# The second expert product in the mixture-of-experts half: block-diagonal staging of the inner activations, full-array matmuls, and the new evacuation of their PSUM banks

A Trainium2 kernel in raw Bass, reviewed for correctness before it was run.

## The reference

~~~python
import numpy as np
import jax
import jax.numpy as jnp
def _softmax(x, axis=-1):
    return jax.nn.softmax(x, axis=axis)
def _gelu(x):
    return jax.nn.gelu(x, approximate=True)
def _silu(x):
    return jax.nn.silu(x)
def _sigmoid(x):
    return jax.nn.sigmoid(x)
def _layernorm(x, axis=-1, eps=1e-05):
    m = jnp.mean(x, axis=axis, keepdims=True)
    v = jnp.var(x, axis=axis, keepdims=True)
    return (x - m) / jnp.sqrt(v + eps)
def _scatter_add(tgt, idx, src, axis=0):
    return tgt.at[idx].add(src)
def _segment_sum(src, seg, n):
    return jax.ops.segment_sum(src, seg, n)
kernel_name = 'mk_seq_preln_d1_jaxref_r4_55715e'
def setup_inputs(seed: int=0):
    np.random.seed(seed)
    _w = jnp.asarray
    def _L0_attn_setup():
        import jax, jax.numpy as jnp
        import numpy as np
        from jax import lax
        L, B, T, C, F = (4, 4, 512, 256, 1024)
        EPS = 1e-05
        def layernorm(x, w, b):
            m = jnp.mean(x, axis=-1, keepdims=True)
            v = jnp.var(x, axis=-1, keepdims=True)
            return (x - m) * lax.rsqrt(v + EPS) * w + b
        def time_shift(x):
            return jnp.pad(x, ((0, 0), (1, 0), (0, 0)))[:, :-1]
        def wkv(time_decay, time_first, k, v):
            w = -jnp.exp(time_decay)
            u = time_first
            kt = jnp.swapaxes(k, 0, 1)
            vt = jnp.swapaxes(v, 0, 1)
            Bn, Cn = (k.shape[0], k.shape[2])
            init = (jnp.zeros((Bn, Cn), k.dtype), jnp.zeros((Bn, Cn), k.dtype), jnp.full((Bn, Cn), -1e+38, k.dtype))
            def step(carry, kv):
                aa, bb, pp = carry
                kk, vv = kv
                ww = u + kk
                qq = jnp.maximum(pp, ww)
                e1 = jnp.exp(pp - qq)
                e2 = jnp.exp(ww - qq)
                out = (e1 * aa + e2 * vv) / (e1 * bb + e2)
                ww2 = pp + w
                qq2 = jnp.maximum(ww2, kk)
                e1b = jnp.exp(ww2 - qq2)
                e2b = jnp.exp(kk - qq2)
                return ((e1b * aa + e2b * vv, e1b * bb + e2b, qq2), out)
            _, out = lax.scan(step, init, (kt, vt))
            return jnp.swapaxes(out, 0, 1)
        key = jax.random.key(seed)
        ks = jax.random.split(key, 16)
        s = 0.02
        d = {}
        d['x'] = jax.random.normal(ks[0], (B, T, C), jnp.float32)
        d['ln0_w'] = jnp.ones((C,), jnp.float32)
        d['ln0_b'] = jnp.zeros((C,), jnp.float32)
        d['ln1_w'] = jnp.ones((L, C), jnp.float32)
        d['ln1_b'] = jnp.zeros((L, C), jnp.float32)
        d['ln2_w'] = jnp.ones((L, C), jnp.float32)
        d['ln2_b'] = jnp.zeros((L, C), jnp.float32)
        d['time_decay'] = jax.random.normal(ks[1], (L, C), jnp.float32) * 0.5
        d['time_first'] = jax.random.normal(ks[2], (L, C), jnp.float32) * 0.5 + jnp.float32(np.log(0.3))
        d['tmk'] = jax.random.uniform(ks[3], (L, C), jnp.float32)
        d['tmv'] = jax.random.uniform(ks[4], (L, C), jnp.float32)
        d['tmr'] = jax.random.uniform(ks[5], (L, C), jnp.float32)
        d['Wk'] = jax.random.normal(ks[6], (L, C, C), jnp.float32) * s
        d['Wv'] = jax.random.normal(ks[7], (L, C, C), jnp.float32) * s
        d['Wr'] = jax.random.normal(ks[8], (L, C, C), jnp.float32) * s
        d['Wo'] = jax.random.normal(ks[9], (L, C, C), jnp.float32) * s
        d['cmk'] = jax.random.uniform(ks[10], (L, C), jnp.float32)
        d['cmr'] = jax.random.uniform(ks[11], (L, C), jnp.float32)
        d['Wck'] = jax.random.normal(ks[12], (L, F, C), jnp.float32) * s
        d['Wcv'] = jax.random.normal(ks[13], (L, C, F), jnp.float32) * s
        d['Wcr'] = jax.random.normal(ks[14], (L, C, C), jnp.float32) * s
        return d
    _L0_attn_in = _L0_attn_setup()
    def _L0_ffn_setup():
        import jax, jax.numpy as jnp
        import numpy as np
        DM, NEXPERTS, SETS, ESIZE = (256, 32, 4, 32)
        B, S = (2, 2048)
        key = jax.random.key(seed)
        ks = jax.random.split(key, 7)
        sc = 0.02
        return {'x': jax.random.normal(ks[0], (B, S, DM), jnp.float32), 'Wc': jax.random.normal(ks[1], (DM, NEXPERTS, SETS), jnp.float32) * sc, 'bc': jax.random.normal(ks[2], (NEXPERTS, SETS), jnp.float32) * sc, 'W1': jax.random.normal(ks[3], (NEXPERTS, SETS, DM, ESIZE), jnp.float32) * sc, 'b1': jax.random.normal(ks[4], (NEXPERTS, SETS, ESIZE), jnp.float32) * sc, 'W2': jax.random.normal(ks[5], (NEXPERTS, SETS, DM, ESIZE), jnp.float32) * sc, 'b2': jax.random.normal(ks[6], (NEXPERTS, SETS, DM), jnp.float32) * sc}
    _L0_ffn_in = _L0_ffn_setup()
    _d = {'L0_attn_x': _L0_attn_in['x'], 'L0_attn_ln0_w': _L0_attn_in['ln0_w'], 'L0_attn_ln0_b': _L0_attn_in['ln0_b'], 'L0_attn_ln1_w': _L0_attn_in['ln1_w'], 'L0_attn_ln1_b': _L0_attn_in['ln1_b'], 'L0_attn_ln2_w': _L0_attn_in['ln2_w'], 'L0_attn_ln2_b': _L0_attn_in['ln2_b'], 'L0_attn_time_decay': _L0_attn_in['time_decay'], 'L0_attn_time_first': _L0_attn_in['time_first'], 'L0_attn_tmk': _L0_attn_in['tmk'], 'L0_attn_tmv': _L0_attn_in['tmv'], 'L0_attn_tmr': _L0_attn_in['tmr'], 'L0_attn_Wk': _L0_attn_in['Wk'], 'L0_attn_Wv': _L0_attn_in['Wv'], 'L0_attn_Wr': _L0_attn_in['Wr'], 'L0_attn_Wo': _L0_attn_in['Wo'], 'L0_attn_cmk': _L0_attn_in['cmk'], 'L0_attn_cmr': _L0_attn_in['cmr'], 'L0_attn_Wck': _L0_attn_in['Wck'], 'L0_attn_Wcv': _L0_attn_in['Wcv'], 'L0_attn_Wcr': _L0_attn_in['Wcr'], 'L0_ffn_Wc': _L0_ffn_in['Wc'], 'L0_ffn_bc': _L0_ffn_in['bc'], 'L0_ffn_W1': _L0_ffn_in['W1'], 'L0_ffn_b1': _L0_ffn_in['b1'], 'L0_ffn_W2': _L0_ffn_in['W2'], 'L0_ffn_b2': _L0_ffn_in['b2']}
    _x0 = _d['L0_attn_x']
    _d['L0_attn_x'] = jax.random.normal(jax.random.fold_in(jax.random.key(seed), 1), (16, 512, 256), dtype=_x0.dtype)
    del _x0
    return _d
def reference(L0_attn_x, L0_attn_ln0_w, L0_attn_ln0_b, L0_attn_ln1_w, L0_attn_ln1_b, L0_attn_ln2_w, L0_attn_ln2_b, L0_attn_time_decay, L0_attn_time_first, L0_attn_tmk, L0_attn_tmv, L0_attn_tmr, L0_attn_Wk, L0_attn_Wv, L0_attn_Wr, L0_attn_Wo, L0_attn_cmk, L0_attn_cmr, L0_attn_Wck, L0_attn_Wcv, L0_attn_Wcr, L0_ffn_Wc, L0_ffn_bc, L0_ffn_W1, L0_ffn_b1, L0_ffn_W2, L0_ffn_b2):
    def _L0_attn_ref(x, ln0_w, ln0_b, ln1_w, ln1_b, ln2_w, ln2_b, time_decay, time_first, tmk, tmv, tmr, Wk, Wv, Wr, Wo, cmk, cmr, Wck, Wcv, Wcr):
        import jax, jax.numpy as jnp
        import numpy as np
        from jax import lax
        L, B, T, C, F = (4, 4, 512, 256, 1024)
        EPS = 1e-05
        def layernorm(x, w, b):
            m = jnp.mean(x, axis=-1, keepdims=True)
            v = jnp.var(x, axis=-1, keepdims=True)
            return (x - m) * lax.rsqrt(v + EPS) * w + b
        def time_shift(x):
            return jnp.pad(x, ((0, 0), (1, 0), (0, 0)))[:, :-1]
        def wkv(time_decay, time_first, k, v):
            w = -jnp.exp(time_decay)
            u = time_first
            kt = jnp.swapaxes(k, 0, 1)
            vt = jnp.swapaxes(v, 0, 1)
            Bn, Cn = (k.shape[0], k.shape[2])
            init = (jnp.zeros((Bn, Cn), k.dtype), jnp.zeros((Bn, Cn), k.dtype), jnp.full((Bn, Cn), -1e+38, k.dtype))
            def step(carry, kv):
                aa, bb, pp = carry
                kk, vv = kv
                ww = u + kk
                qq = jnp.maximum(pp, ww)
                e1 = jnp.exp(pp - qq)
                e2 = jnp.exp(ww - qq)
                out = (e1 * aa + e2 * vv) / (e1 * bb + e2)
                ww2 = pp + w
                qq2 = jnp.maximum(ww2, kk)
                e1b = jnp.exp(ww2 - qq2)
                e2b = jnp.exp(kk - qq2)
                return ((e1b * aa + e2b * vv, e1b * bb + e2b, qq2), out)
            _, out = lax.scan(step, init, (kt, vt))
            return jnp.swapaxes(out, 0, 1)
        x = layernorm(x, ln0_w, ln0_b)
        for l in range(L):
            h = layernorm(x, ln1_w[l], ln1_b[l])
            hh = time_shift(h)
            xk = h * tmk[l] + hh * (1 - tmk[l])
            xv = h * tmv[l] + hh * (1 - tmv[l])
            xr = h * tmr[l] + hh * (1 - tmr[l])
            k = jnp.einsum('btc,oc->bto', xk, Wk[l])
            v = jnp.einsum('btc,oc->bto', xv, Wv[l])
            sr = jax.nn.sigmoid(jnp.einsum('btc,oc->bto', xr, Wr[l]))
            rwkv = sr * wkv(time_decay[l], time_first[l], k, v)
            x = x + jnp.einsum('bto,co->btc', rwkv, Wo[l])
            h = layernorm(x, ln2_w[l], ln2_b[l])
            hh = time_shift(h)
            xk = h * cmk[l] + hh * (1 - cmk[l])
            xr = h * cmr[l] + hh * (1 - cmr[l])
            kf = jnp.einsum('btc,fc->btf', xk, Wck[l])
            kf = jnp.square(jax.nn.relu(kf))
            kv = jnp.einsum('btf,cf->btc', kf, Wcv[l])
            x = x + jax.nn.sigmoid(jnp.einsum('btc,oc->bto', xr, Wcr[l])) * kv
        return x
    def _L0_ffn_ref(x, Wc, bc, W1, b1, W2, b2):
        import jax, jax.numpy as jnp
        import numpy as np
        DM, NEXPERTS, SETS, ESIZE = (256, 32, 4, 32)
        B, S = (2, 2048)
        b, s, d = x.shape
        g = Wc.shape[1]
        grouped = x.reshape(b, s // g, g, d)
        logits = jnp.einsum('bntd,des->bntes', grouped, Wc) + bc
        tie = jnp.linspace(0.0, 1e-06, g, dtype=x.dtype).reshape(-1, 1, 1)
        logits = logits + tie
        perm = (logits == jnp.max(logits, axis=-3, keepdims=True)).astype(x.dtype)
        permuted = jnp.einsum('bntd,bntes->bnesd', grouped, perm)
        inner = jax.nn.relu(jnp.einsum('bnesd,esdf->bnesf', permuted, W1) + b1)
        result_permuted = jnp.einsum('bnesf,esdf->bnesd', inner, W2) + b2
        result = jnp.einsum('bnesd,bntes->bntd', result_permuted, perm)
        return result.reshape(b, s, d)
    x = L0_attn_x
    x = x + _L0_attn_ref(_layernorm(x, axis=-1), L0_attn_ln0_w, L0_attn_ln0_b, L0_attn_ln1_w, L0_attn_ln1_b, L0_attn_ln2_w, L0_attn_ln2_b, L0_attn_time_decay, L0_attn_time_first, L0_attn_tmk, L0_attn_tmv, L0_attn_tmr, L0_attn_Wk, L0_attn_Wv, L0_attn_Wr, L0_attn_Wo, L0_attn_cmk, L0_attn_cmr, L0_attn_Wck, L0_attn_Wcv, L0_attn_Wcr)
    x = x + _L0_ffn_ref(_layernorm(x, axis=-1), L0_ffn_Wc, L0_ffn_bc, L0_ffn_W1, L0_ffn_b1, L0_ffn_W2, L0_ffn_b2)
    return x
_drawn_inputs = setup_inputs
def setup_inputs(seed=0):
    import zlib
    import numpy as np
    out = dict(_drawn_inputs(seed))
    spreads = {'L0_attn_ln0_w': (1.0, 0.2),
     'L0_attn_ln0_b': (0.0, 0.1),
     'L0_attn_ln1_w': (1.0, 0.6),
     'L0_attn_ln1_b': (0.0, 0.8),
     'L0_attn_ln2_w': (1.0, 0.6),
     'L0_attn_ln2_b': (0.0, 0.8)}
    factors = {'L0_attn_time_decay': 7.362,
     'L0_attn_time_first': 8.0,
     'L0_attn_tmk': 8.0,
     'L0_attn_tmv': 5.827,
     'L0_attn_tmr': 8.0,
     'L0_attn_Wk': 8.0,
     'L0_attn_Wr': 8.0,
     'L0_attn_cmk': 3.485,
     'L0_attn_cmr': 8.0,
     'L0_attn_Wcr': 8.0,
     'L0_ffn_W1': 2.719,
     'L0_ffn_b1': 47.852,
     'L0_ffn_b2': 2.882}
    for name, (base, spread) in spreads.items():
        noise = np.random.default_rng([zlib.crc32(name.encode()), seed]).standard_normal(out[name].shape)
        drawn = base * np.exp(spread * noise) if base else spread * noise
        out[name] = jnp.asarray(drawn.astype(out[name].dtype))
    for name, factor in factors.items():
        out[name] = (out[name] * factor).astype(out[name].dtype)
    return out
~~~

## The kernel before

This version passed the check below.

Parts that the change does not touch are left out, as marked.

~~~python
import concourse.bass as bass
from concourse import mybir
from contextlib import ExitStack
F32 = mybir.dt.float32
F32R = mybir.dt.float32r
ALU = mybir.AluOpType
ACT = mybir.ActivationFunctionType
AX = mybir.AxisListType
P = 128
SEQS, T, C, F = 16, 512, 256, 1024
LAYERS = 4
CB, FB, TT = C // P, F // P, T // P
STEPS = LAYERS * SEQS
EPS = 1e-5
NEG = -1e38
(LN1W, LN1B, LN2W, LN2B, DECAY, FIRST, TMK, TMV, TMR, CMK, CMR) = range(11)
NPAR = 11
SLOTS = 5
PASSES = ((0, 0), (0, 1), (1, 0))
G = 32
E_, S_, EF = 32, 4, 32
ES = E_ * S_
CHUNKS = 2
CH = SEQS // CHUNKS
NG = CH * T // G
GT = P // G
OCT = 8
# ... lines 28 to 32 left out
def rwkv_moe(nc, x_in, ln0, par_in, kvr_in, wo_in, wck_in, wcr_in, wcv_in, ident_in,
             wc_in, bctie_in, w1_in, b1_in, w2_in, b2_in, out):
    outer = ExitStack()
    with outer:
        ident = outer.enter_context(nc.sbuf_tensor("ident", [P, P], F32))
        eps_pow = outer.enter_context(nc.sbuf_tensor("eps_pow", [P, TT], F32))
        x_mem = nc.dram_tensor("x_mem", (SEQS, T, C), F32, kind="Internal").ap()
        layers(nc, ident, eps_pow, x_mem, x_in, ln0, ident_in, par_in, kvr_in, wo_in, wck_in, wcr_in, wcv_in)
        experts(nc, ident, eps_pow, x_mem, x_in, wc_in, bctie_in, w1_in, b1_in, w2_in, b2_in, out)
def layers(nc, ident, eps_pow, x_mem, x_in, ln0, ident_in, par_in, kvr_in, wo_in, wck_in, wcr_in, wcv_in):
    ctx = ExitStack()
    with ctx:
        def sb(name, shape):
            return ctx.enter_context(nc.sbuf_tensor(name, shape, F32))
        def halves(name, shape):
            return [ctx.enter_context(nc.sbuf_tensor(name + end, shape, F32R)) for end in ("_hi", "_lo")]
        def sem(name):
            return ctx.enter_context(nc.semaphore(name))
        U = [P, CB, T]
# ... lines 52 to 80 left out
        pairs = [ctx.enter_context(nc.psum_tensor(f"pair{a}", [P, 2, 512], F32)) for a in range(4)]
# ... lines 82 to 114 left out
        def pipeline(engine, step):
            step(0, True)
            step(1, True, 0)
            step(2, True)
            with engine.Fori(3, SEQS - 2) as i:
                step(i, True)
            with engine.Fori(SEQS - 2, SEQS + 1) as i:
                step(i, False)
# ... lines 123 to 136 left out
        def _(sp):
# ... lines 138 to 181 left out
            gate_weights(0)
            step(0, True)
            step(1, True, 0)
            step(2, True)
            with sp.Fori(3, SEQS - 2) as i:
                step(i, True)
            step(SEQS - 2, False)
            step(SEQS - 1, False)
# ... lines 190 to 298 left out
        def _(act):
            def affine(pair, a, n, ready):
# ... lines 301 to 307 left out
                for cb in range(CB):
                    last = act.activation(h[a][:, cb, 1:], pair[:, cb, :], ACT.Identity,
                                          bias=col(bi, n, cb), scale=col(wi, n, cb))
                last.then_inc(ready, 1)
# ... lines 312 to 319 left out
            def kf_high(m, j):
# ... lines 321 to 323 left out
                act.activation(kf[0][:, 2 * j:2 * j + 2, :].rearrange("p a b -> p (a b)"), whole[:, j % 2, :],
                               ACT.Identity).then_inc(kf_hi, 1)
            def weights_high(w, k, l, used):
                act.wait_ge(w_staged, 32 * l + 16 * k + 16)
                if later(l):
                    act.wait_ge(used, (SEQS if k else 4 * SEQS) * l)
                act.activation(w[0][:].rearrange("p a b -> p (a b)"), whole[:].rearrange("p a b -> p (a b)"),
                               ACT.Identity).then_inc(w_hi, 1)
            def step(i, first, l=None):
                now, prev, nxt = inside(i), inside(i - 1), inside(i + 1)
                if now:
                    act.wait_ge(k_done, i + 1)
                    if prev:
                        act.wait_ge(rw_ready, i)
                    act.activation(k_sb[:], pairs[0][:], ACT.Identity).then_inc(k_copied, 1)
                    act.wait_ge(v_done, i + 1)
                    act.activation(v_sb[:], pairs[1][:], ACT.Identity).then_inc(v_copied, 1)
                if prev:
                    affine(pairs[2], 1, i - 1, hs[1])
# ... lines 343 to 353 left out
                if prev:
                    act.wait_ge(mixed2, 2 * i)
                    if later(i - 1):
                        act.wait_ge(ck_done, 4 * i - 4)
                    act.activation(xk2h[0][:], xk2[:], ACT.Identity).then_inc(xk2_hi, 1)
                if now:
                    act.wait_ge(r_done, i + 1)
# ... lines 361 to 441 left out
        def _(dve):
# ... lines 443 to 491 left out
            def step(i, first, l=None):
# ... lines 493 to 507 left out
                    normalise(1, i - 1, rows(1))
                if now:
                    dve.wait_ge(pp_ready, i + 1)
                    for cb in range(CB):
                        last = dve.scalar_tensor_tensor(nd[:, cb, :], k_sb[:, cb, :], col(FIRST, i, cb), pp[:, cb, 0:T],
                                                        ALU.add, ALU.subtract)
                    last.then_inc(nd_ready, 1)
                if nxt:
                    if not first:
                        held(dve, spare[:], x_loaded, 16 * (i + 1) + 16)
                    else:
                        held(dve, spare[:], x_first, i + 2)
                    norm_stats(0, i + 1)
                if now:
                    dve.wait_ge(nd_ready, i + 1)
                    dve.tensor_scalar(e12[:, 0], nd[:], -1.0, 0.0, ALU.mult, ALU.min).then_inc(e12_arg, 1)
                    dve.tensor_scalar(e12[:, 1], nd[:], 0.0, None, ALU.min).then_inc(e12_arg, 1)
                if nxt:
                    normalise(0, i + 1, rows(0))
                if l is not None:
                    weights_low(wck_w, 0, l)
                if prev:
                    dve.wait_ge(ds_[1], i)
                    if later(i - 1):
                        dve.wait_ge(cr_done, i - 1)
                    mix(xr2, 1, CMR, i - 1, mixed2)
                    mix(xk2, 1, CMK, i - 1, mixed2)
                if now:
                    dve.wait_ge(e1b_ready, i + 1)
                    dve.wait_ge(e2b_ready, i + 1)
                    for cb in range(CB):
                        last = dve.tensor_tensor_scan(bb[:, cb, 1:], e1b[:, cb, :], e2b[:, cb, :], 0.0, ALU.mult, ALU.add)
                    last.then_inc(states, 1)
                    dve.wait_ge(ev_ready, i + 1)
                    for cb in range(CB):
                        last = dve.tensor_tensor_scan(aa[:, cb, 1:], e1b[:, cb, :], nd[:, cb, :], 0.0, ALU.mult, ALU.add)
                    last.then_inc(states, 1)
                    dve.wait_ge(e12_ready, i + 1)
                    dve.wait_ge(states, 2 * i + 2)
                    dve.tensor_tensor(m1[:], aa[:, :, 0:T], e12[:, 0], ALU.mult).then_inc(m1_ready, 1)
                    dve.tensor_tensor(e12[:, 0], bb[:, :, 0:T], e12[:, 0], ALU.mult).then_inc(m3_ready, 1)
                    dve.wait_ge(m1_ready, i + 1)
                    dve.wait_ge(m2_ready, i + 1)
                    dve.tensor_tensor(m1[:], m1[:], v_sb[:], ALU.add).then_inc(num_ready, 1)
                    dve.wait_ge(m3_ready, i + 1)
                    dve.tensor_tensor(e12[:, 0], e12[:, 0], e12[:, 1], ALU.add).then_inc(den_ready, 1)
                if l is not None:
                    weights_low(wcv_w, 1, l)
                if first:
                    first_stats(i + 2)
                if old:
                    xs = slot(i - 2)
                    dve.wait_ge(cv_done, i - 1)
                    dve.wait_ge(th2_ready, i - 1)
                    t2 = th2[:, bass.ds(i % 2, 1), :].rearrange("p a (t c) -> p (a t) c", t=TT)
                    pair = pairs[3][:].rearrange("p a (b c) -> p (a b) c", c=C)
                    dve.scalar_tensor_tensor(t2, t2, 1.0, pair, ALU.add, ALU.mult).then_inc(gated2, 1)
                    dve.wait_ge(gated2, i - 1)
                    dve.scalar_tensor_tensor(xs, t2, 0.5, xs, ALU.mult, ALU.add).then_inc(x_done, 1)
                if now:
                    dve.wait_ge(th_ready, i + 1)
                    dve.wait_ge(num_ready, i + 1)
                    dve.scalar_tensor_tensor(m1[:], th[:], 1.0, m1[:], ALU.add, ALU.mult).then_inc(gated, 1)
                if first:
                    first_norm(i + 2)
                if nxt:
                    mix1(i + 1)
                if prev:
                    square(i - 1, 0)
                if now:
                    dve.wait_ge(rden_ready, i + 1)
                    dve.wait_ge(gated, i + 1)
                    if prev:
                        dve.wait_ge(xk2_lo, i)
                    dve.tensor_tensor(rw[:], m1[:], e12[:, 0], ALU.mult).then_inc(rw_ready, 1)
                if prev:
                    square(i - 1, 1)
                if nxt:
                    mix(xr, 0, TMR, i + 1, mixed1)
                if first:
                    second_norm(i + 2)
                if prev:
                    square(i - 1, 2)
                    square(i - 1, 3)
            for a in range(2):
                dve.memset(h[a][:, :, 0:1], 0.0).then_inc(edges, 1)
            dve.memset(pp[:, :, 0:1], NEG).then_inc(edges, 1)
            dve.memset(aa[:, :, 0:1], 0.0).then_inc(edges, 1)
            dve.memset(bb[:, :, 0:1], 0.0).then_inc(edges, 1)
            dve.wait_ge(par_exp, 1)
            dve.tensor_scalar(par[:, DECAY], par[:, DECAY], -1.0, None, ALU.mult).then_inc(par_ready, 1)
            dve.wait_ge(const_loaded, 32)
            for n in range(2):
                first_stats(n)
                first_norm(n)
                second_norm(n)
            held(dve, spare[:], x_first, 1)
            norm_stats(0, 0)
            normalise(0, 0, rows(0))
            mix1(0)
            mix(xr, 0, TMR, 0, mixed1)
            pipeline(dve, step)
def experts(nc, ident, eps_pow, x_mem, x_in, wc_in, bctie_in, w1_in, b1_in, w2_in, b2_in, out):
    ROWS = E_ * NG // (TT * C)
    ctx = ExitStack()
    with ctx:
        def sb(name, shape):
            return ctx.enter_context(nc.sbuf_tensor(name, shape, F32))
        def sem(name):
            return ctx.enter_context(nc.semaphore(name))
        spare = sb("spare_e", [P, 1])
        wc = sb("wc", [P, CB, ES])
        bct = sb("bct", [P, 1 + G])
        b1 = sb("b1", [P, E_])
        b2 = sb("b2", [P, C])
        st, mv = sb("st_e", [P, TT, 6]), sb("mv_e", [P, TT, 2])
        ve, rstd = sb("ve_e", [P, TT]), sb("rstd_e", [P, TT])
        xa = sb("xa", [P, ROWS, TT, C])
        gmax = sb("gmax", [P, T // G])
        perm = sb("perm", [P, CH, T])
        work = sb("work", [P, 2 * TT * C])
        xnT = work[:, 0:CB * T].rearrange("p (cb t) -> p cb t", cb=CB)
        pT = work[:, CB * T:CB * T + 2 * TT * ES].rearrange("p (b t es) -> p b t es", b=2, t=TT)
        res = work[:].rearrange("p (b g c) -> p b g c", b=2, g=GT)
        big = sb("big", [P, CB * ES * NG])
        perm_x = big[:].rearrange("p (cb es n) -> p cb es n", cb=CB, es=ES)
        res_t = big[:].rearrange("p (n cb es) -> p n cb es", cb=CB, es=ES)
        inner = sb("inner", [P, E_, NG])
        xi = inner[:].rearrange("p e n -> p (e n)").rearrange("p (b t c) -> p b t c", b=ROWS, t=TT)
        ring = sb("ring", [P, 2, OCT * C])
        w1 = ring[:].rearrange("p b (cb es f) -> p b cb es f", cb=CB, es=OCT * S_)
        w2 = ring[:].rearrange("p b (e c) -> p b e c", e=OCT)
        banks = [ctx.enter_context(nc.psum_tensor(f"bank{a}", [P, 512], F32)) for a in range(8)]
        x1_mem = nc.dram_tensor("x1_mem", (SEQS, T, C), F32, kind="Internal").ap()
        NOCT = E_ // OCT
        loaded, chunk_free = sem("loaded"), sem("chunk_free")
        xo_loaded, x1_done, x1_stored = sem("xo_loaded"), sem("x1_done"), sem("x1_stored")
        stats, aggr, var, rs, xn = sem("stats_e"), sem("aggr_e"), sem("var_e"), sem("rs_e"), sem("xn_e")
        trd, xT, lgd, lgs, gm, perm_ok = sem("trd"), sem("xT"), sem("lgd"), sem("lgs"), sem("gm"), sem("perm_ok")
        pTd, pTc = sem("pTd"), sem("pTc")
        gat = sem("gat")
        gat_act, gat_dve = sem("gat_act"), sem("gat_dve")
        w_loaded, w1d, inn = sem("w_loaded"), sem("w1d"), sem("inn")
        w2d, res_act, res_dve = sem("w2d"), sem("res_act"), sem("res_dve")
        rtd, rc, od, fin = sem("rtd"), sem("rc"), sem("od"), sem("fin")
        xr_loaded, stored = sem("xr_loaded"), sem("stored")
        block = ctx.enter_context(nc.Block())
        def dram_rows(mem, n):
            return mem[bass.ds(n, 1)].rearrange("s (t p) c -> p (s t) c", p=P)
        B1 = E_ // 4
        C1 = E_ // 2
        TD = CH * TT
        @block.sync
        def _(sp):
            for dst, src in ((wc, wc_in), (bct, bctie_in), (b1, b1_in), (b2, b2_in)):
                sp.dma_start(dst[:], src).then_inc(loaded, 16)
            def fetch(c, s):
                n = CH * c + s
                if n:
                    sp.wait_ge(xo_loaded, 32 * n)
                sp.dma_start(xa[:, s % ROWS], dram_rows(x_mem, n)).then_inc(xo_loaded, 16)
                sp.dma_start(xi[:, s % ROWS], dram_rows(x_in, n)).then_inc(xo_loaded, 16)
            def fetch_x1(c, s):
                n = CH * c + s
                if n:
                    sp.wait_ge(xr_loaded, 16 * n)
                sp.dma_start(xa[:, s % ROWS], dram_rows(x1_mem, n)).then_inc(xr_loaded, 16)
            def weights(mem, c, k, q):
                if c or k:
                    sp.wait_ge(w_loaded, 16 * (2 * NOCT * c + k))
                sp.dma_start(ring[:, k % 2], mem[q]).then_inc(w_loaded, 16)
            for c in range(CHUNKS):
                sp.wait_ge(chunk_free, c + 1)
                weights(w1_in, c, 0, 0)
                weights(w1_in, c, 1, 1)
                for s in range(ROWS):
                    fetch(c, s)
                for s in range(CH):
                    n = CH * c + s
                    sp.wait_ge(x1_done, n + 1)
                    if n:
                        sp.wait_ge(x1_stored, 16 * n)
                    sp.dma_start(dram_rows(x1_mem, n), xa[:, s % ROWS]).then_inc(x1_stored, 16)
                    if s + ROWS < CH:
                        sp.wait_ge(gat, 2 * n + 2)
                        sp.wait_ge(x1_stored, 16 * n + 16)
                        fetch(c, s + ROWS)
                sp.wait_ge(xn, CH * c + CH)
                for k in range(2, 2 * NOCT):
                    if k < NOCT + 2:
                        sp.wait_ge(w1d, B1 * c + (k - 1) * (OCT // 4))
                    else:
                        sp.wait_ge(w2d, C1 * c + (k - 1 - NOCT) * (OCT // 2))
                    weights(w1_in if k < NOCT else w2_in, c, k, k % NOCT)
                sp.wait_ge(x1_stored, 16 * (CH * c + CH))
                for s in range(ROWS):
                    fetch_x1(c, s)
                for s in range(CH):
                    n = CH * c + s
                    sp.wait_ge(fin, TT * n + TT)
                    if n:
                        sp.wait_ge(stored, 16 * n)
                    sp.dma_start(dram_rows(out, n), xa[:, s % ROWS]).then_inc(stored, 16)
                    if s + ROWS < CH:
                        sp.wait_ge(stored, 16 * n + 16)
                        fetch_x1(c, s + ROWS)
            sp.wait_ge(stored, 16 * SEQS)
        @block.gpsimd
        def _(pool):
            with pool.Fori(0, SEQS) as n:
                pool.wait_ge(var, n + 1)
                pool.tensor_tensor(rstd[:], ve[:], eps_pow[:], ALU.pow).then_inc(rs, 1)
        @block.tensor
        def _(pe):
            pe.wait_ge(loaded, 64)
            def transpose_norm(c, s):
                n = CH * c + s
                pe.wait_ge(xn, n + 1)
                if s:
                    pe.wait_ge(xT, n)
                for cb in range(CB):
                    for t in range(TT):
                        last = pe.transpose(banks[cb][:, t * P:(t + 1) * P], xi[:, s % ROWS, t, cb * P:(cb + 1) * P], ident[:])
                last.then_inc(trd, 1)
            def logits(c, s):
                n = CH * c + s
                pe.wait_ge(xT, n + 1)
                if s:
                    pe.wait_ge(lgs, n)
                for cb in range(CB):
                    last = pe.matmul(banks[2][:], wc[:, cb, :], xnT[:, cb, :], start=cb == 0, stop=cb == CB - 1)
                last.then_inc(lgd, 1)
            def transpose_perm(c, s):
                n = CH * c + s
                pe.wait_ge(perm_ok, n + 1)
                if s:
                    pe.wait_ge(pTc, n)
                for t in range(TT):
                    last = pe.transpose(banks[3][:, t * P:(t + 1) * P], perm[:, s, t * P:(t + 1) * P], ident[:])
                last.then_inc(pTd, 1)
            def gather(c, s, r):
                k = 2 * s + r
                if r == 0:
                    pe.wait_ge(pTc, CH * c + s + 1)
                if k:
                    pe.wait_ge(gat_act, 2 * CH * c + k)
                    pe.wait_ge(gat_dve, 2 * CH * c + k)
                for t in range(2):
                    for g in range(GT):
                        for cb in range(CB):
                            last = pe.matmul(banks[4 + g][:, (t * CB + cb) * ES:(t * CB + cb + 1) * ES],
                                             xi[G * g:G * g + G, s % ROWS, 2 * r + t, cb * P:(cb + 1) * P],
                                             pT[G * g:G * g + G, s % 2, 2 * r + t, :], start=True, stop=True,
                                             tile_position=(G * g, 0))
                last.then_inc(gat, 1)
            with pe.Fori(0, CHUNKS) as c:
                pe.wait_ge(chunk_free, c + 1)
                transpose_norm(c, 0)
                logits(c, 0)
                transpose_perm(c, 0)
                for s in range(CH):
                    if s + 1 < CH:
                        transpose_norm(c, s + 1)
                    gather(c, s, 0)
                    if s + 1 < CH:
                        logits(c, s + 1)
                    gather(c, s, 1)
                    if s + 1 < CH:
                        transpose_perm(c, s + 1)
                pe.wait_ge(gat_act, 2 * CH * (c + 1))
                pe.wait_ge(gat_dve, 2 * CH * (c + 1))
                for q in range(B1):
                    if q % (OCT // 4) == 0:
                        pe.wait_ge(w_loaded, 16 * (2 * NOCT * c + q // (OCT // 4)) + 16)
                    if q >= 4:
                        pe.wait_ge(inn, E_ * c + 4 * (q - 3))
                    for j in range(4):
                        e = 4 * q + j
                        for cb in range(CB):
                            for s in range(S_):
                                last = pe.matmul(banks[4 + q % 4][EF * s:EF * s + EF, j * NG:(j + 1) * NG],
                                                 w1[:, (e // OCT) % 2, cb, (e % OCT) * S_ + s, :],
                                                 perm_x[:, cb, e * S_ + s, :], start=cb == 0, stop=cb == CB - 1,
                                                 tile_position=(0, EF * s))
                    last.then_inc(w1d, 1)
                for q in range(C1):
                    if q % (OCT // 2) == 0:
                        pe.wait_ge(w_loaded, 16 * (2 * NOCT * c + NOCT + q // (OCT // 2)) + 16)
                    if q == 0:
                        pe.wait_ge(inn, E_ * (c + 1))
                    if q >= 2:
                        pe.wait_ge(res_act, C1 * c + q - 1)
                        pe.wait_ge(res_dve, C1 * c + q - 1)
                    for j in range(2):
                        e = 2 * q + j
                        for s in range(S_):
                            for cb in range(CB):
                                last = pe.matmul(banks[4 * (q % 2) + s][:, (j * CB + cb) * NG:(j * CB + cb + 1) * NG],
                                                 w2[EF * s:EF * s + EF, (e // OCT) % 2, e % OCT, cb * P:(cb + 1) * P],
                                                 inner[EF * s:EF * s + EF, e, :], start=True, stop=True,
                                                 tile_position=(EF * s, 0))
                    last.then_inc(w2d, 1)
                pe.wait_ge(res_act, C1 * (c + 1))
                pe.wait_ge(res_dve, C1 * (c + 1))
                def back(t):
                    if t >= 2:
                        pe.wait_ge(rc, 2 * (TD * c + t - 1))
                    for g in range(GT):
                        for cb in range(CB):
                            last = pe.transpose(banks[2 * (t % 2) + g // 2][:, ((g % 2) * CB + cb) * P:((g % 2) * CB + cb + 1) * P],
                                                res_t[:, GT * t + g, cb, :], ident[:])
                    last.then_inc(rtd, 1)
                back(0)
                for t in range(TD):
                    if t + 1 < TD:
                        back(t + 1)
                    pe.wait_ge(rc, 2 * (TD * c + t) + 2)
                    if t >= 2:
                        pe.wait_ge(fin, TD * c + t - 1)
                    for g in range(GT):
                        last = pe.matmul(banks[4 + t % 2][G * g:G * g + G, 0:C],
                                         perm[:, t // TT, (t % TT) * P + g * G:(t % TT) * P + (g + 1) * G],
                                         res[:, t % 2, g, :], start=True, stop=True, tile_position=(0, G * g))
                    last.then_inc(od, 1)
        @block.scalar
        def _(act):
            with act.Fori(0, CHUNKS) as c:
                act.wait_ge(chunk_free, c + 1)
                def channels(s):
                    n = CH * c + s
                    act.wait_ge(trd, n + 1)
                    if s:
                        act.wait_ge(lgd, n)
                    for cb in range(CB):
                        last = act.activation(xnT[:, cb, :], banks[cb][:], ACT.Identity)
                    last.then_inc(xT, 1)
                def perm_rows(s):
                    act.wait_ge(pTd, CH * c + s + 1)
                    if s >= 2:
                        act.wait_ge(gat, 2 * (CH * c + s) - 2)
                    act.activation(pT[:, s % 2], banks[3][:].rearrange("p (t es) -> p t es", t=TT), ACT.Identity).then_inc(pTc, 1)
                channels(0)
                perm_rows(0)
                for s in range(CH):
                    if s + 1 < CH:
                        channels(s + 1)
                    for r in range(2):
                        act.wait_ge(gat, 2 * (CH * c + s) + r + 1)
                        for g in range(2):
                            n0 = GT * (TT * s + 2 * r) + g
                            last = act.activation(perm_x[:, :, :, n0:n0 + GT + 1:GT].rearrange("p cb es t -> p t cb es"),
                                                  banks[4 + g][:].rearrange("p (t cb es) -> p t cb es", t=2, cb=CB), ACT.Identity)
                        last.then_inc(gat_act, 1)
                    if s + 1 < CH:
                        perm_rows(s + 1)
                for q in range(C1):
                    act.wait_ge(w2d, C1 * c + q + 1)
                    for s in range(2):
                        last = act.activation(
                            res_t[:, :, :, 2 * q * S_ + s:2 * q * S_ + s + S_ + 1:S_].rearrange("p n cb e -> p e cb n"),
                            banks[4 * (q % 2) + s][:].rearrange("p (e cb n) -> p e cb n", e=2, cb=CB), ACT.Identity)
                    last.then_inc(res_act, 1)
        @block.vector
        def _(dve):
            dve.wait_ge(loaded, 64)
            dve.memset(spare[:], 0.0).then_inc(chunk_free, 1)
            with dve.Fori(0, CHUNKS) as c:
                def norm(s):
                    n = CH * c + s
                    dve.wait_ge(xo_loaded, 32 * n + 32)
                    xs, xw = xa[:, s % ROWS], xi[:, s % ROWS]
                    dve.tensor_tensor(xs, xs, xw, ALU.add).then_inc(x1_done, 1)
                    held(dve, spare[:], x1_done, n + 1)
                    for t in range(TT):
                        last = dve.bn_stats(st[:, t, :], xs[:, t, :])
                    last.then_inc(stats, 1)
                    held(dve, spare[:], stats, n + 1)
                    for t in range(TT):
                        last = dve.bn_aggr(mv[:, t, :], st[:, t, :])
                    last.then_inc(aggr, 1)
                    dve.wait_ge(aggr, n + 1)
                    dve.tensor_scalar(ve[:], mv[:, :, 1], EPS, None, ALU.add).then_inc(var, 1)
                    dve.wait_ge(rs, n + 1)
                    for t in range(TT):
                        last = dve.tensor_scalar(xw[:, t, :], xs[:, t, :], mv[:, t, 0:1], rstd[:, t:t + 1],
                                                 ALU.subtract, ALU.mult)
                    last.then_inc(xn, 1)
                def choose(s):
                    n = CH * c + s
                    dve.wait_ge(lgd, n + 1)
                    l3 = perm[:, s, :].rearrange("p (n t) -> p n t", t=G)
                    dve.scalar_tensor_tensor(l3, banks[2][:].rearrange("p (n t) -> p n t", t=G), bct[:, 0:1],
                                             bct[:, 1:].unsqueeze(1).to_broadcast([P, T // G, G]), ALU.add, ALU.add)\
                       .then_inc(lgs, 1)
                    dve.wait_ge(lgs, n + 1)
                    dve.tensor_reduce(gmax[:], l3, AX.X, ALU.max).then_inc(gm, 1)
                    dve.wait_ge(gm, n + 1)
                    dve.tensor_tensor(l3, l3, gmax[:].unsqueeze(2).to_broadcast([P, T // G, G]), ALU.is_equal).then_inc(perm_ok, 1)
                norm(0)
                choose(0)
                norm(1)
                for s in range(CH):
                    if s + 2 < CH:
                        norm(s + 2)
                    for r in range(2):
                        dve.wait_ge(gat, 2 * (CH * c + s) + r + 1)
                        for g in range(2, GT):
                            n0 = GT * (TT * s + 2 * r) + g
                            last = dve.tensor_copy(perm_x[:, :, :, n0:n0 + GT + 1:GT].rearrange("p cb es t -> p t cb es"),
                                                   banks[4 + g][:].rearrange("p (t cb es) -> p t cb es", t=2, cb=CB))
                        last.then_inc(gat_dve, 1)
                        if r == 0 and s + 1 < CH:
                            choose(s + 1)
                for e in range(E_):
                    if e % 4 == 0:
                        dve.wait_ge(w1d, B1 * c + e // 4 + 1)
                    dve.tensor_scalar(inner[:, e, :], banks[4 + (e // 4) % 4][:, (e % 4) * NG:(e % 4 + 1) * NG],
                                      b1[:, e:e + 1], 0.0, ALU.add, ALU.max).then_inc(inn, 1)
                for q in range(C1):
                    dve.wait_ge(w2d, C1 * c + q + 1)
                    for s in range(2, S_):
                        last = dve.tensor_copy(
                            res_t[:, :, :, 2 * q * S_ + s:2 * q * S_ + s + S_ + 1:S_].rearrange("p n cb e -> p e cb n"),
                            banks[4 * (q % 2) + s][:].rearrange("p (e cb n) -> p e cb n", e=2, cb=CB))
                    last.then_inc(res_dve, 1)
                def add(t):
                    if t % TT == 0:
                        dve.wait_ge(xr_loaded, 16 * (CH * c + t // TT) + 16)
                    dve.wait_ge(od, TD * c + t + 1)
                    xs = xa[:, (t // TT) % ROWS, t % TT, :]
                    dve.tensor_tensor(xs, xs, banks[4 + t % 2][:, 0:C], ALU.add).then_inc(fin, 1)
                for t in range(TD):
                    dve.wait_ge(rtd, TD * c + t + 1)
                    if t >= 2:
                        dve.wait_ge(od, TD * c + t - 1)
                    for a in range(2):
                        dve.tensor_tensor(res[:, t % 2, 2 * a:2 * a + 2, :],
                                          banks[2 * (t % 2) + a][:].rearrange("p (g c) -> p g c", g=2),
                                          b2[:].unsqueeze(1).to_broadcast([P, 2, C]), ALU.add).then_inc(rc, 1)
                    if t:
                        add(t - 1)
                add(TD - 1)
                dve.wait_ge(stored, 16 * CH * (c + 1))
                dve.memset(spare[:], 0.0).then_inc(chunk_free, 1)
def kernel(**inputs):
    import numpy as np
    import concourse.bacc as bacc
    from concourse.bass_utils import run_bass_kernel_spmd
    a = {n: np.asarray(v) for n, v in inputs.items()}
    f = np.float32
    def cols(v):
        return v.reshape(LAYERS, CB, P).transpose(2, 0, 1)
    def rows(v, nb):
        l, o, i = v.shape
        return v.transpose(0, 2, 1).reshape(l, nb, P, o).transpose(0, 2, 1, 3).reshape(l, P, nb * o)
    L0 = {n[8:]: v for n, v in a.items() if n.startswith("L0_attn_")}
    names = ["ln1_w", "ln1_b", "ln2_w", "ln2_b", "time_decay", "time_first", "tmk", "tmv", "tmr", "cmk", "cmr"]
    arrays = {
        "x_in": L0["x"],
        "ln0": np.stack([L0["ln0_w"], L0["ln0_b"]]),
        "par_in": np.stack([cols(L0[n]) for n in names], axis=1),
        "kvr_in": np.concatenate([rows(L0[n], CB) for n in ("Wk", "Wv", "Wr")], axis=2),
        "wo_in": rows(L0["Wo"], CB),
        "wck_in": rows(L0["Wck"], CB),
        "wcr_in": rows(L0["Wcr"], CB),
        "wcv_in": rows(L0["Wcv"], FB),
        "ident_in": np.eye(P, dtype=f),
        "wc_in": a["L0_ffn_Wc"].reshape(CB, P, ES).transpose(1, 0, 2),
        "bctie_in": np.concatenate([a["L0_ffn_bc"].reshape(ES, 1),
                                    np.broadcast_to(np.linspace(0.0, 1e-6, G, dtype=f), (ES, G))], axis=1),
        "w1_in": a["L0_ffn_W1"].reshape(E_ // OCT, OCT * S_, CB, P, EF).transpose(0, 3, 2, 1, 4).reshape(E_ // OCT, P, OCT * C),
        "b1_in": a["L0_ffn_b1"].transpose(1, 2, 0).reshape(S_ * EF, E_),
        "w2_in": a["L0_ffn_W2"].reshape(E_ // OCT, OCT, S_, C, EF).transpose(0, 2, 4, 1, 3).reshape(E_ // OCT, P, OCT * C),
        "b2_in": a["L0_ffn_b2"].reshape(ES, C),
    }
    nc = bacc.Bacc("TRN2", target_bir_lowering=False, num_devices=1)
    args = {}
    for n, v in arrays.items():
        arrays[n] = v = np.ascontiguousarray(v)
        args[n] = nc.dram_tensor(n, v.shape, mybir.dt.from_np(v.dtype), kind="ExternalInput").ap()
    args["out"] = nc.dram_tensor("out", (SEQS, T, C), F32, kind="ExternalOutput").ap()
    rwkv_moe(nc, **args)
    r = run_bass_kernel_spmd(nc, [arrays], core_ids=[0])
    return r.results[0]["out"]
~~~

## The change

The second expert product used four 32-row matmuls per expert and channel half, one per set. The new version lays the four sets of one expert out as a block-diagonal [128, 512] operand in `work`, which is idle during this phase and is zeroed once per chunk. One full 128-row matmul per channel half then serves all four sets and fills one PSUM bank. ScalarE stages sets 0 and 1 and VectorE sets 2 and 3 through a ring of four slots; ScalarE evacuates the even expert of each pair and VectorE the odd one.

~~~diff
--- before.py
+++ after.py
@@ -608,8 +608,9 @@
             mix(xr, 0, TMR, 0, mixed1)
             pipeline(dve, step)
 def experts(nc, ident, eps_pow, x_mem, x_in, wc_in, bctie_in, w1_in, b1_in, w2_in, b2_in, out):
     ROWS = E_ * NG // (TT * C)
+    SPREAD = 2 * TT * C // (S_ * NG)
     ctx = ExitStack()
     with ctx:
         def sb(name, shape):
             return ctx.enter_context(nc.sbuf_tensor(name, shape, F32))
@@ -627,8 +628,9 @@
         perm = sb("perm", [P, CH, T])
         work = sb("work", [P, 2 * TT * C])
         xnT = work[:, 0:CB * T].rearrange("p (cb t) -> p cb t", cb=CB)
         pT = work[:, CB * T:CB * T + 2 * TT * ES].rearrange("p (b t es) -> p b t es", b=2, t=TT)
+        spread = work[:].rearrange("p (b s n) -> p b s n", b=SPREAD, s=S_)
         res = work[:].rearrange("p (b g c) -> p b g c", b=2, g=GT)
         big = sb("big", [P, CB * ES * NG])
         perm_x = big[:].rearrange("p (cb es n) -> p cb es n", cb=CB, es=ES)
         res_t = big[:].rearrange("p (n cb es) -> p n cb es", cb=CB, es=ES)
@@ -647,8 +649,9 @@
         pTd, pTc = sem("pTd"), sem("pTc")
         gat = sem("gat")
         gat_act, gat_dve = sem("gat_act"), sem("gat_dve")
         w_loaded, w1d, inn = sem("w_loaded"), sem("w1d"), sem("inn")
+        zeroed, spread_act, spread_dve = sem("zeroed"), sem("spread_act"), sem("spread_dve")
         w2d, res_act, res_dve = sem("w2d"), sem("res_act"), sem("res_dve")
         rtd, rc, od, fin = sem("rtd"), sem("rc"), sem("od"), sem("fin")
         xr_loaded, stored = sem("xr_loaded"), sem("stored")
         block = ctx.enter_context(nc.Block())
@@ -792,21 +795,19 @@
                     last.then_inc(w1d, 1)
                 for q in range(C1):
                     if q % (OCT // 2) == 0:
                         pe.wait_ge(w_loaded, 16 * (2 * NOCT * c + NOCT + q // (OCT // 2)) + 16)
-                    if q == 0:
-                        pe.wait_ge(inn, E_ * (c + 1))
                     if q >= 2:
                         pe.wait_ge(res_act, C1 * c + q - 1)
                         pe.wait_ge(res_dve, C1 * c + q - 1)
                     for j in range(2):
                         e = 2 * q + j
-                        for s in range(S_):
-                            for cb in range(CB):
-                                last = pe.matmul(banks[4 * (q % 2) + s][:, (j * CB + cb) * NG:(j * CB + cb + 1) * NG],
-                                                 w2[EF * s:EF * s + EF, (e // OCT) % 2, e % OCT, cb * P:(cb + 1) * P],
-                                                 inner[EF * s:EF * s + EF, e, :], start=True, stop=True,
-                                                 tile_position=(EF * s, 0))
+                        pe.wait_ge(spread_act, E_ * c + e + 1)
+                        pe.wait_ge(spread_dve, E_ * c + e + 1)
+                        for cb in range(CB):
+                            last = pe.matmul(banks[4 * (q % 2) + CB * j + cb][:],
+                                             w2[:, (e // OCT) % 2, e % OCT, cb * P:(cb + 1) * P],
+                                             spread[:, e % SPREAD].rearrange("p s n -> p (s n)"), start=True, stop=True)
                     last.then_inc(w2d, 1)
                 pe.wait_ge(res_act, C1 * (c + 1))
                 pe.wait_ge(res_dve, C1 * (c + 1))
                 def back(t):
@@ -859,14 +860,24 @@
                                                   banks[4 + g][:].rearrange("p (t cb es) -> p t cb es", t=2, cb=CB), ACT.Identity)
                         last.then_inc(gat_act, 1)
                     if s + 1 < CH:
                         perm_rows(s + 1)
+                act.wait_ge(zeroed, c + 1)
+                def spread_low(e):
+                    act.wait_ge(inn, E_ * c + e + 1)
+                    for s in range(S_ // 2):
+                        last = act.activation(spread[EF * s:EF * s + EF, e % SPREAD, s, :], inner[EF * s:EF * s + EF, e, :],
+                                              ACT.Identity)
+                    last.then_inc(spread_act, 1)
+                for e in range(SPREAD):
+                    spread_low(e)
                 for q in range(C1):
                     act.wait_ge(w2d, C1 * c + q + 1)
-                    for s in range(2):
-                        last = act.activation(
-                            res_t[:, :, :, 2 * q * S_ + s:2 * q * S_ + s + S_ + 1:S_].rearrange("p n cb e -> p e cb n"),
-                            banks[4 * (q % 2) + s][:].rearrange("p (e cb n) -> p e cb n", e=2, cb=CB), ACT.Identity)
+                    for e in range(2 * q + SPREAD, min(2 * q + SPREAD + 2, E_)):
+                        spread_low(e)
+                    for cb in range(CB):
+                        last = act.activation(res_t[:, :, cb, 2 * q * S_:(2 * q + 1) * S_].rearrange("p n s -> p s n"),
+                                              banks[4 * (q % 2) + cb][:].rearrange("p (s n) -> p s n", s=S_), ACT.Identity)
                     last.then_inc(res_act, 1)
         @block.vector
         def _(dve):
             dve.wait_ge(loaded, 64)
@@ -917,19 +928,28 @@
                                                    banks[4 + g][:].rearrange("p (t cb es) -> p t cb es", t=2, cb=CB))
                         last.then_inc(gat_dve, 1)
                         if r == 0 and s + 1 < CH:
                             choose(s + 1)
+                dve.memset(work[:], 0.0).then_inc(zeroed, 1)
                 for e in range(E_):
                     if e % 4 == 0:
                         dve.wait_ge(w1d, B1 * c + e // 4 + 1)
                     dve.tensor_scalar(inner[:, e, :], banks[4 + (e // 4) % 4][:, (e % 4) * NG:(e % 4 + 1) * NG],
                                       b1[:, e:e + 1], 0.0, ALU.add, ALU.max).then_inc(inn, 1)
+                def spread_high(e):
+                    dve.wait_ge(inn, E_ * c + e + 1)
+                    for s in range(S_ // 2, S_):
+                        last = dve.tensor_copy(spread[EF * s:EF * s + EF, e % SPREAD, s, :], inner[EF * s:EF * s + EF, e, :])
+                    last.then_inc(spread_dve, 1)
+                for e in range(SPREAD):
+                    spread_high(e)
                 for q in range(C1):
                     dve.wait_ge(w2d, C1 * c + q + 1)
-                    for s in range(2, S_):
-                        last = dve.tensor_copy(
-                            res_t[:, :, :, 2 * q * S_ + s:2 * q * S_ + s + S_ + 1:S_].rearrange("p n cb e -> p e cb n"),
-                            banks[4 * (q % 2) + s][:].rearrange("p (e cb n) -> p e cb n", e=2, cb=CB))
+                    for e in range(2 * q + SPREAD, min(2 * q + SPREAD + 2, E_)):
+                        spread_high(e)
+                    for cb in range(CB):
+                        last = dve.tensor_copy(res_t[:, :, cb, (2 * q + 1) * S_:(2 * q + 2) * S_].rearrange("p n s -> p s n"),
+                                               banks[4 * (q % 2) + CB + cb][:].rearrange("p (s n) -> p s n", s=S_))
                     last.then_inc(res_dve, 1)
                 def add(t):
                     if t % TT == 0:
                         dve.wait_ge(xr_loaded, 16 * (CH * c + t // TT) + 16)
~~~

## The check

The check is the build for the chip, then a run in the instruction-level simulator with its race detector on. The run must end, and the outputs must be finite and agree with the reference within bounds. The ways it can end:

A. it passes
B. a data race: two accesses to the same memory (SBUF, PSUM or DRAM) that nothing orders, a PSUM bank conflict among them
C. a semaphore race: a wait that different increments can meet, or an increment or clear that is not ordered with a wait and can change what the wait sees
D. deadlock or hang: instructions wait on each other for ever, whether the build finds the cycle, the simulator stops, or the run times out
E. NaN or inf turns up in an output or on the way
F. wrong values: finite, but they differ from the reference by more than the check allows
G. a read of memory that was never written or still holds another tile's data, or an access out of bounds
H. the build refuses the kernel: no space, an operand or instruction that the hardware rules do not allow, or a check of the builder such as low-precision accumulation
I. the chip stops the program with an error

## The review, before the run

**Shapes and layout.** `SPREAD = 2 * TT * C // (S_ * NG)` is 2048 / 512 = 4, so `spread` covers `work` exactly.
- `w2` has partition s·32+f and `inner` has the same. With zeros off the diagonal, `spread[:, e % SPREAD]` gives output [c, (s n)] = Σ_f W2·inner for set s alone.
- N is 512 fp32, exactly one bank.
- Bank `4 * (q % 2) + CB * j + cb` takes 0–3 for even q and 4–7 for odd q.
- ScalarE copies j=0 to es columns 8q..8q+3. VectorE copies j=1 to 8q+4..8q+7. Both match es = 4e+s. Both sides of each copy are [128, 4, 128].

**Zeroing `work` (aliases xnT, pT, res).** Before the memset, VectorE has passed `dve.wait_ge(gat, 2 * (CH * c + s) + r + 1)` with s=7, r=1, which is 16c+16.
- That is the last gather, so every PE read of pT is done. `logits(c, 7)` is earlier in PE order, so xnT is free too.
- ScalarE's last writes there were acquired by PE through `xT` and `pTc`.
- ScalarE's staging waits on `zeroed >= c + 1`, with one increment per chunk.
- VectorE's staging waits on `inn`, whose increments follow the memset on the same engine.
- Off-diagonal blocks are never written afterwards, so zeros survive slot reuse and no NaN is read.

**Staging counts.** Experts 0..3 come first, then 2q+4 and 2q+5 for q = 0..13. The `min(..., E_)` bound empties q = 14 and 15. That is 4 + 28 = 32 per chunk on each engine, matching `E_ * c + e + 1`.

**Slot reuse.** Experts 2q+4 and 2q+5 reuse the slots of 2q and 2q+1. Both writers first wait `w2d >= C1 * c + q + 1`, so PE has finished them.

**Deadlock.** PE at q=0,1 needs only the preloaded four experts. At q=2 it needs experts 4 and 5, staged after `w2d` reaches 16c+1, and `res_act`/`res_dve` at 16c+1, which follow in the same trip. No wait points forward.

**The removed wait `inn >= E_ * (c + 1)`.** This deserves the least trust. It protected the first two of these three things.
- PE's read of `inner`: PE no longer reads it. Both stagers wait `inn >= E_ * c + e + 1`.
- Banks 4–7, last read by VectorE for experts 16..31 and overwritten at q=1: PE waits `spread_dve >= E_ * c + 3`. That copy follows all 32 `inner` instructions in VectorE order. The passing version already relies on a later instruction's increment covering earlier ones (`last.then_inc(stats, 1)`, `last.then_inc(xn, 1)`). Q=0 uses banks 0–3, which the first product does not touch.
- perm_x, aliased by res_t in `big`: res_t is written only after `w2d`, which follows every first-product matmul on PE.

**Other reuse.**
- Banks at q≥2 wait for the evacuation of q−2. The two evacuating engines read different banks.
- `res` overwrites `work` only after `rtd`, which follows all second-product matmuls.
- `inner` aliases `xi`. The next chunk's DMA waits `chunk_free`, which follows ScalarE's last read through `spread_act`, PE and `rtd`.
- The weight ring waits on `w2d` at 16c+4 and 16c+8, and four q per octet still holds.

**Partition rules.** Staging copies read and write the same 32 partitions, starting at 0, 32, 64 or 96. Each has one tensor input, so no pair of inputs in different quadrants arises. ScalarE on a partition slice with default bias is new in the visible code, which leaves a small build risk.

**Numerics.** The extra terms are exact zeros times finite weights, added in fp32. Every matmul is a whole group (`start=True, stop=True`) owning its whole bank. The Trainium skill's page on PSUM says a starting matmul clears the flags of the whole bank in the quadrants written, so nothing shared is lost.

**Space.** No new SBUF or PSUM tensor is added; there are three new semaphores.

Chances: A 90, B 3, C 1, D 1, E 0.5, F 1.5, G 0.5, H 2, I 0.5.
Forecast: A.

## The result

The version passed the check.

## Which parts matter

Each of these was run through the same check:

- the change without its part at lines 803 to 808 (from `for s in range(S_):`) of the kernel before: failed with a data race ("PsumBankConflict: PSUM bank conflict (core 0): PE WRITE(bank4) and the earlier DVE READ(bank4) both use PSUM bank 4, partitions 0-31, and nothing orders them: the earlier instruction is DVE instruction #4764 and engine PE is only synchronized with DVE instructions through #4760. Two engines may not access one 2048-byte PSUM bank within the same 32-partition quadrant at the same time, reads included and whether or not their bytes overlap (here partitions 0-127 on DVE and 0-127 on PE): the bank is one single-ported RAM per partition and the hardware does n")
- the change without its part at lines 921 to 931 (from `for e in range(E_):`) of the kernel before: deadlocked ("DeadlockException: Deadlock detected! / simulate(): machine quiescent with 8 timeline(s) still parked — deadlock: /   core 0 I-10058: parked on SemWait { wait: SyncWait { sync_type: semaphore, id: 207, ant_name: Some("zeroed"), wait_mode: sem_ge_reg, wait_value: None, wait_reg: Some("Activation_tmp_8564") }, receive_overhead_ns: 4 }")

## Why

The risk lies in what the change took away: PE's wait `pe.wait_ge(inn, E_ * (c + 1))` before the second product. Every access that it alone ordered, and that remains, needed a new order.

**Banks 4–7.**
- The first product leaves experts 16..31 in banks 4–7, and VectorE reads them into `inner`.
- Within the first product, PE's last wait is `pe.wait_ge(inn, E_ * c + 4 * (q - 3))` at q=7, which is 32c+16. That covers experts 0..15 only.
- In the second product, q=0 writes banks 0–3 and q=1 writes bank 4 first.
- What now covers experts 16..31 is `pe.wait_ge(spread_dve, E_ * c + e + 1)`. Its increments come from `spread_high`, which stands after all 32 `inner` instructions in VectorE order. The wait for e=0 is already enough.

The first run with a part left out supports this. With the old matmul body kept, the `inn` wait gone and the two `spread_*` waits absent, PE's write to bank 4 met an earlier VectorE read: "engine PE is only synchronized with DVE instructions through #4760", and the read is #4764. A gap of four fits experts 16..19 after expert 15, though the tool's numbering is not tied to experts above.

**The zeroing.**
- `dve.memset(work[:], 0.0).then_inc(zeroed, 1)` follows `dve.wait_ge(gat, ...)` at 16c+16, so PE has finished with `xnT` and `pT`.
- ScalarE's wait `act.wait_ge(zeroed, c + 1)` stands after its gather loop and before `spread_low`. The increment stands after VectorE's gather loop and before the `inner` loop.
- With the VectorE part left out, nothing increments `zeroed` or `spread_dve`. ScalarE was the parked timeline printed; the message counts 8 parked in all and shows only this one.
- Had only the fill been dropped and the increment kept, the off-diagonal blocks would hold stale `xnT` and `pT` values. These are finite, since the two together fill `work`, so wrong numbers would be the expected failure (not run).

**The staging ring.**
- Four experts are staged before the loop; trips q=0..13 stage two more each. That is 32 per chunk on each engine, which matches `E_ * c + e + 1`.
- The overwrite of a slot stands after `wait_ge(w2d, C1 * c + q + 1)`, so PE has read it.
- Without the first four, ScalarE's and VectorE's first `w2d` wait would stand before any staging. PE's wait on `spread_act` at e=0 stands before the first `w2d` increment, so each side would wait for the other (not run).

**Layout and values.** Each set's 32 rows meet only that set's 128 columns, and the rest is zero. The bank index `4 * (q % 2) + CB * j + cb` agrees with ScalarE reading j=0 into columns 8q..8q+3 and VectorE reading j=1 into 8q+4..8q+7. Exchanging the two evacuation ranges would pair experts wrongly (not run). The full version passed, so the values stay within the bounds.

**Not settled.** No run removes the `spread_act` wait alone, the memset alone, or the `w2d` wait before slot reuse. Both runs shown drop a whole part, so they show that each part is needed beside the rest of the change, and nothing about each line in it.

## On a chip

The simulator pass does not show the run time on a chip, nor whether one full-array matmul beats the four 32-row matmuls it replaces. By the Trainium skill's page on VectorE perf modes, the known Vector hang needs two SBUF tensor inputs starting in different quadrants; the new staging copies have one input each, so in that model none of them can be the instruction that sets up such a hang. Nothing shown was run on a chip.

## The review in hindsight

The review was right. The deciding step was treating the removed `inn` wait as the place of least trust and listing what it had protected. For banks 4–7 it wrote "PE waits `spread_dve >= E_ * c + 3`" and noted that this copy follows all 32 `inner` instructions in VectorE order. The first run with a part left out failed on exactly that hazard, bank 4 between PE and VectorE, once those waits were missing.

A shorter form of the argument holds too. PE's wait for e=0, `spread_dve >= E_ * c + 1`, already covers the banks at q=0, so the argument did not need to wait until q=1. This does not weaken the conclusion.

Its check of `zeroed`, one increment per chunk against `c + 1`, dealt with the wait that the second run with a part left out printed.

## What to carry to other kernels

When a change deletes a semaphore wait, list every buffer and PSUM bank the wait protected, beyond the operand it was named for, and find a new order for each. A wait on a later VectorE instruction can take over, as `spread_dve` did here for the bank reads; check by count and program order that its increment follows the last protected access, and that it is attached to an engine instruction or a drain rather than to a nop with neither a wait for that work nor a drain before it, whose increment does not show that earlier work has completed. The Trainium skill's page on PSUM makes such a slip costly, since any two of TensorE, ScalarE and VectorE on one bank and quadrant at the same time collide. A new semaphore also ties the engines' parts together: leave out the part that increments it and the waiter parks.
